# A change to a kernel

A Trainium2 kernel in Tile. Each change is traced through the code before it is run; then its result is given, and at the end why.

## The inputs

From the reference program:

~~~python
kernel_name = 'mk_decoder_postln_d2_seqx_r4_847a3f'
~~~

The reference program's inputs, by name, type and shape:

~~~text
x: float32 [16, 128, 512]
ctx_512: float32 [16, 128, 128]
L0_attn_wq: float32 [512, 512]
L0_attn_bq: float32 [512]
L0_attn_wk: float32 [128, 512]
L0_attn_bk: float32 [128]
L0_attn_wv: float32 [128, 512]
L0_attn_bv: float32 [128]
L0_attn_wo: float32 [512, 512]
L0_attn_bo: float32 [512]
L0_xattn_Wq: float32 [2048, 512]
L0_xattn_w_kc_q: float32 [16, 128, 384]
L0_xattn_w_kc_kv: float32 [16, 128, 128]
L0_xattn_W_qr: float32 [16, 384, 64]
L0_xattn_W_kr: float32 [16, 128, 64]
L0_xattn_Wo: float32 [512, 2048]
L0_ffn_w1: float32 [1408, 512]
L0_ffn_w2: float32 [1408, 512]
L0_ffn_w3: float32 [512, 1408]
L1_attn_Wqkv: float32 [512, 1536]
L1_attn_bqkv: float32 [1536]
L1_attn_Wout: float32 [512, 512]
L1_attn_bout: float32 [512]
L1_attn_slopes: float32 [16]
L1_xattn_Wq: float32 [512, 512]
L1_xattn_Wkv_expand: float32 [1024, 128]
L1_xattn_Wout: float32 [512, 512]
L1_ffn_gate_weight: float32 [8, 512]
L1_ffn_gate_up_weights: float32 [8, 704, 512]
L1_ffn_down_weights: float32 [8, 512, 352]
L1_ffn_shared_gate_up: float32 [1408, 512]
L1_ffn_shared_down: float32 [512, 704]
~~~

## The kernel

This version passes the check below. Parts that the changes do not touch are left out, as marked.

~~~python
import math
from contextlib import ExitStack
import numpy as np
import concourse.bass as bass
import concourse.tile as tile
from concourse import mybir
from concourse._compat import with_exitstack
from concourse.bass_types import dram_disjoint_views
from concourse.masks import make_identity
F32 = mybir.dt.float32
F32R = mybir.dt.float32r
AF = mybir.ActivationFunctionType
ALU = mybir.AluOpType
AX = mybir.AxisListType
P = 128
NB = 16
D = 512
KC = D // P
H = 16
HD = 32
KV = 4
DC = 128
R = 64
DCQ = 384
F0 = 1408
NF0 = F0 // P
NP = 8
PW = D * F0 // P // NP
E = 8
FE = 352
NX = E + 2
ECH = (128, 128, 96)
RAW = D + DCQ + 3 * R + DC + D
EW = KC * 2 * FE + 3 * D
NT = 2 * NB + E - 1
NEG = -1.0e30
EPS = 1e-5
@with_exitstack
def decoder_kernel(ctx: ExitStack, tc: tile.TileContext, a: dict, out: bass.AP):
    nc = tc.nc
    const = ctx.enter_context(tc.tile_pool(name="const", bufs=1))
    xp = ctx.enter_context(tc.tile_pool(name="x", bufs=1))
    small = ctx.enter_context(tc.tile_pool(name="small", bufs=6))
    dram = ctx.enter_context(tc.tile_pool(name="dram", bufs=1, space=bass.MemoryType.DRAM))
    class Banks:
        guard = None
        def share(self, **banks):
            self.close()
            self.guard = tc.tile_pool(
                name="psum", bufs=1, space=bass.MemoryType.PSUM, reuse_waits="tile"
            )
            self.pool, self.banks = self.guard.__enter__(), banks
        def close(self):
            if self.guard is not None:
                self.guard.__exit__(None, None, None)
    psum = Banks()
    def bank(tag, shape, name):
        return psum.pool.tile(shape, F32, tag=tag, name=name, bufs=psum.banks[tag])
    psum.share(mm=2, sc=4, pt=2)
    ident = const.tile([P, P], F32, tag="ident", name="ident")
    make_identity(nc, ident)
    nhalf = const.tile([P, 1], F32, tag="nhalf", name="nhalf")
    nc.gpsimd.memset(nhalf, -0.5)
    ones = const.tile([P, P], F32, tag="ones", name="ones")
    nc.gpsimd.memset(ones, 1.0)
    def load_const(name, shape, src, pool=const):
        t = pool.tile(shape, F32, tag=name, name=name)
        nc.sync.dma_start(t, src)
        return t
    x = [xp.tile([P, D], F32, tag=f"x{b}", name=f"x{b}") for b in range(NB)]
    def load_x(b0, b1):
        for b in range(b0, b1):
            nc.sync.dma_start(x[b], a["x"][b])
    def bc(t, n):
        return t.unsqueeze(1).broadcast_to([t.shape[0], n, t.shape[1]])
    def bc4(t, n):
        return t.unsqueeze(1).broadcast_to([t.shape[0], n, t.shape[1], t.shape[2]])
    def spread(t, n):
        return t.unsqueeze(2).broadcast_to([t.shape[0], t.shape[1], n])
    def statistics(b, engine=nc.gpsimd):
        st = small.tile([P, 6], F32, tag="st", name="st")
        nc.vector.bn_stats(st, x[b])
        mv = small.tile([P, 2], F32, tag="mv", name="mv")
        nc.vector.bn_aggr(mv, st)
        ve = small.tile([P, 1], F32, tag="ve", name="ve")
        engine.tensor_scalar(ve, mv[:, 1:2], EPS, None, ALU.add)
        rstd = small.tile([P, 1], F32, tag="rstd", name="rstd")
        nc.gpsimd.tensor_tensor(rstd, ve, nhalf, ALU.pow)
        return mv[:, 0:1], rstd
    def layernorm(b):
        mean, rstd = statistics(b)
        nc.vector.tensor_scalar(x[b], x[b], mean, rstd, ALU.subtract, ALU.mult)
    def transpose_x(xT, b, at):
        tr = bank("mm", [P, KC, P], "tr")
        for k in range(KC):
            nc.tensor.transpose(tr[:, k, :], x[b][:, k * P : (k + 1) * P], ident)
        nc.scalar.copy(xT[:, :, at : at + P], tr)
    def chain(tasks, name, pairs, then):
        got = {}
        def one(n, lhsT, rhs):
            if n == 0:
                got["p"] = bank("mm", [P, D], name)
            nc.tensor.matmul(got["p"], lhsT=lhsT, rhs=rhs, start=(n == 0), stop=(n == len(pairs) - 1))
            if n == len(pairs) - 1:
                then(got["p"])
        for n, (lhsT, rhs) in enumerate(pairs):
            tasks.append((0.86, lambda n=n, lhsT=lhsT, rhs=rhs: one(n, lhsT, rhs)))
    def project_out(oT, wo, b):
        po = bank("mm", [P, D], "po")
        for c in range(KC):
            nc.tensor.matmul(po, lhsT=oT[:, c, :], rhs=wo[:, c, :], start=(c == 0), stop=(c == KC - 1))
        nc.vector.tensor_tensor(x[b], x[b], po, ALU.add)
        layernorm(b)
    class Pipeline:
        def __init__(self, lags):
            self.lags, self.items, self.n = lags, [], 0
        def step(self):
            for stage, lag in sorted(enumerate(self.lags), key=lambda s: s[1]):
                i = self.n - lag
                if 0 <= i < len(self.items):
                    self.items[i][stage]()
            self.n += 1
        def push(self, stages):
            self.items.append(stages)
            self.step()
        def drain(self):
            for _ in range(max(self.lags)):
                self.step()
    class Softmax:
        def __init__(self, pool, sc, mask, p=None):
            self.pool, self.sc, self.mask, self.p = pool, sc, mask, p
        def start(self):
            src = self.sc
            if self.mask is not None:
                src = self.pool.tile([P, 4, P], F32, tag="t", name="t", bufs=3)
                nc.vector.tensor_tensor(src, self.sc, bc(self.mask, 4), ALU.add)
            nmx = small.tile([P, 4], F32, tag="nmx", name="nmx")
            nc.vector.tensor_reduce(nmx, src, axis=AX.X, op=ALU.max, negate=True)
            self.sm = small.tile([P, 4], F32, tag="sm", name="sm")
            if self.p is None:
                self.p = self.pool.tile([P, 4, P], F32, tag="p", name="p", bufs=5)
# ... lines 142 to 145 left out
        def finish(self):
            rs = small.tile([P, 4], F32, tag="rs", name="rs")
            nc.vector.reciprocal(rs, self.sm)
            nc.gpsimd.tensor_tensor(self.p, self.p, spread(rs, P), ALU.mult)
        def turn(self):
            pt = bank("pt", [P, 4, P], "pt")
            for j in range(4):
                nc.tensor.transpose(pt[:, j, :], self.p[:, j, :], ident)
            self.pT = self.pool.tile([P, 4, P], F32, tag="pT", name="pT", bufs=5)
            nc.vector.tensor_copy(self.pT, pt)
    class Share:
        def __init__(self, tasks, parts):
            self.tasks, self.parts, self.part, self.at, self.spent = tasks, parts, 0, 0, 0.0
            self.cost = sum(c for c, _ in tasks)
        def deal(self):
            self.part += 1
            upto = self.cost * self.part / self.parts
            while self.at < len(self.tasks) and (self.spent < upto - 0.5 or self.part >= self.parts):
                cost, run = self.tasks[self.at]
                run()
                self.spent += cost
                self.at += 1
        def rest(self):
            self.parts = self.part
            self.deal()
    def attend(pool, mask, wo, prepare, score, value):
        held = {}
        share = Share(prepare(0), 1)
        share.deal()
        late = []
        for n in range(NB + 2):
# ... lines 177 to 183 left out
            if n >= 2:
                av = bank("pt", [P, KC, P], "av")
                value(av, n - 2, [s.pT for s in held.pop(n - 2)])
                oT = pool.tile([P, KC, P], F32, tag="oT", name="oT", bufs=2)
# ... lines 188 to 200 left out
    GB = 4
    TG = GB * P
    NG = NB // GB
    p2w = tc.tile_pool(name="p2w", bufs=1, side="right")
    p2w_ = p2w.__enter__()
    wqr = p2w_.tile([P, KC, H * R], F32, tag="wqr", name="wqr")
    mT = [p2w_.tile([P, D], F32, tag=f"mT{h}", name=f"mT{h}") for h in range(H)]
    wkr = p2w_.tile([P, H * R], F32, tag="wkr", name="wkr")
    def fold(pool, i, raw, take):
        ch = pool.tile([P, 2, R], F32, tag="ch", name="ch", bufs=2)
        def inner():
            pc = bank("mm", [P, 2, R], "pc")
            for j in range(2):
                for q in range(3):
                    nc.tensor.matmul(
                        pc[:, j, :], lhsT=raw[:, j, D + q * P : D + (q + 1) * P],
                        rhs=raw[:, j, D + DCQ + q * R : D + DCQ + (q + 1) * R], start=(q == 0), stop=(q == 2),
                    )
            nc.vector.tensor_copy(ch, pc)
        def behind(j):
            o = D + DCQ + 3 * R
            pm = bank("mm", [P, D], "pm")
            nc.tensor.matmul(pm, lhsT=raw[:, j, o : o + DC], rhs=raw[:, j, o + DC : o + DC + D], start=True, stop=True)
            take(mT[2 * i + j], pm)
        def outer():
            pg = bank("mm", [P, KC, 2, R], "pg")
            for k in range(KC):
                for j in range(2):
                    nc.tensor.matmul(
                        pg[:, k, j, :], lhsT=raw[:, j, k * P : (k + 1) * P], rhs=ch[:, j, :], start=True, stop=True
                    )
            nc.vector.tensor_copy(wqr[:, :, i * P : (i + 1) * P], pg.rearrange("p k j r -> p k (j r)"))
        return [(1.4, inner), (0.86, lambda: behind(0)), (0.86, lambda: behind(1)), (1.9, outer)]
    with tc.tile_pool(name="p1", bufs=1) as p1:
        wr = p1.tile([P, KC, 640], F32, tag="wr", name="wr")
        wv = p1.tile([P, KC, P], F32, tag="wv", name="wv")
        cols = p1.tile([P, 4, 5], F32, tag="cols", name="cols")
        bv = p1.tile([P, P], F32, tag="bv", name="bv")
        bo = p1.tile([P, D], F32, tag="bo", name="bo")
        wo = p1.tile([P, KC, D], F32, tag="wo", name="wo")
        br = p1.tile([P, 5], F32, tag="br", name="br")
        b2 = p1.tile([P, 5], F32, tag="b2", name="b2")
        with tc.tile_pool(name="p1a", bufs=1, side="right") as p1a:
            rsn = p1a.tile([P, 640], F32, tag="rsn", name="rsn")
            nc.sync.dma_start(rsn, a["rope_s"].partition_broadcast(P))
            rc = p1a.tile([P, 640], F32, tag="rc", name="rc")
            nc.sync.dma_start(rc, a["rope_c"].partition_broadcast(P))
            w = p1a.tile([P, KC, 640], F32, tag="w", name="w")
# ... lines 249 to 258 left out
            for c in range(5):
                at = slice(c * P, (c + 1) * P)
                t1 = p1a.tile([P, KC, 4, 2, 16], F32, tag="t1", name="t1", bufs=2)
# ... lines 262 to 276 left out
        LATE = H // 2 - 2
# ... lines 278 to 280 left out
        rawp = tc.tile_pool(name="raw", bufs=2, side="right", reuse_waits="tile")
        rawp_ = rawp.__enter__()
        def folds(i0, i1):
            tasks = []
            for i in range(i0, i1):
                raw = rawp_.tile([P, 2, RAW], F32, tag="raw", name=f"raw{i}")
                nc.sync.dma_start(raw, a["l0x_raw"][i].rearrange("p (h n) -> p h n", h=2))
                tasks += fold(p1, i, raw, nc.scalar.copy)
            return tasks
        groups = {}
        def prepare(g):
            if g == NG:
                return folds(2, LATE)
            xT = p1.tile([P, KC, TG], F32, tag="xT", name="xT")
            qkT = p1.tile([P, 5, TG], F32, tag="qkT", name="qkT", bufs=2)
            v = p1.tile([P, GB, P], F32, tag="v", name="v", bufs=2)
            groups[g] = qkT, v
            tasks = []
            def turn(i):
                transpose_x(xT, g * GB + i, i * P)
                nc.gpsimd.tensor_tensor(x[g * GB + i], x[g * GB + i], bo, ALU.add)
# ... lines 302 to 308 left out
            def values_in(i):
                if i == 0:
                    got["pv"] = bank("mm", [P, GB, P], "pv")
                for k in range(KC):
                    nc.tensor.matmul(
                        got["pv"][:, i, :], lhsT=xT[:, k, i * P : (i + 1) * P], rhs=wv[:, k, :],
                        start=(k == 0), stop=(k == KC - 1),
                    )
                if i == GB - 1:
                    nc.vector.tensor_tensor(v, got["pv"], bc(bv, GB), ALU.add)
            tasks += [(0.93, lambda i=i: values_in(i)) for i in range(GB)]
            return tasks + (folds(g - 2, g - 1) if g >= 2 else [])
        def score(sc, n):
            qkT = groups[n // GB][0]
            toks = slice(n % GB * P, (n % GB + 1) * P)
            for j in range(4):
                for c in range(KV):
                    rows = slice(c * HD, (c + 1) * HD)
                    nc.tensor.matmul(sc[c][:, j, :], lhsT=qkT[rows, j, toks], rhs=qkT[rows, 4, toks], start=True, stop=True)
        def value(av, n, pT):
            v = groups[n // GB][1]
            for c in range(KV):
                rows = slice(c * HD, (c + 1) * HD)
                nc.tensor.matmul(av[rows], lhsT=v[:, n % GB, rows], rhs=pT[c], start=True, stop=True)
        attend(p1, mask1, wo, prepare, score, value)
        rawp.__exit__(None, None, None)
    pre_pool = tc.tile_pool(name="pre", bufs=2, reuse_waits="tile")
    pre = pre_pool.__enter__()
    class Ternary:
        def __init__(self, pool):
            self.pool, self.w, self.part, self.th = pool, {}, {}, {}
        def load(self, n, q, pool):
            raw = pool.tile([P, PW], F32, tag="piece", name="piece", bufs=2)
            nc.sync.dma_start(raw, a[f"l0f_w{n + 1}"][:, q * PW : (q + 1) * PW])
            return raw
        def add(self, n, q):
            raw = self.load(n, q, self.pool)
            if q == 0:
                self.part[n] = self.pool.tile([P, NP], F32, tag="part", name="part", bufs=2)
# ... lines 348 to 350 left out
            if q == NP - 1:
                one = small.tile([P, 1], F32, tag="one", name="one")
# ... lines 353 to 355 left out
                th = const.tile([P, 2], F32, tag=f"th{n}", name=f"th{n}")
                mean = small.tile([P, 1], F32, tag="mean", name="mean")
# ... lines 358 to 361 left out
        def cut(self, n, q, pool):
            raw = self.load(n, q, pool)
            if q == 0:
                home = pre if n < 2 else pool
                self.w[n] = home.tile([P, F0 * KC], F32R, tag="pre" if n < 2 else "w3", name=f"ffn_w{n}")
            out = self.w[n][:, q * PW : (q + 1) * PW]
            nc.vector.tensor_scalar(out, raw, self.th[n][:, 1:2], None, ALU.is_lt)
            nc.vector.scalar_tensor_tensor(out, raw, self.th[n][:, 0:1], out, ALU.is_gt, ALU.subtract)
    with tc.tile_pool(name="p2", bufs=1, reuse_waits="tile") as p2:
        psum.share(mm=2, sc=2, av=4)
# ... lines 372 to 374 left out
        Q = P // 4
        dkv = dram.tile([NB, P, DC], F32, tag="dkv", name="dkv")
        hd = DC // 2
        def rotate(g):
            blocks = slice(g * GB, (g + 1) * GB)
            ct = p2.tile([P, GB, DC], F32, tag="ct", name="ct")
            nc.sync.dma_start(ct, a["ctx"][blocks].rearrange("b l d -> l b d"))
            kvr = p2.tile([P, GB, DC], F32, tag="kvr", name="kvr")
            t2 = p2.tile([P, GB, DC], F32, tag="t2", name="t2")
            nc.gpsimd.tensor_tensor(t2[:, :, 0:hd], ct[:, :, hd:DC], bc(s2[:, 0:hd], GB), ALU.mult)
            nc.gpsimd.tensor_tensor(t2[:, :, hd:DC], ct[:, :, 0:hd], bc(s2[:, hd:DC], GB), ALU.mult)
            nc.gpsimd.tensor_tensor(kvr, ct, bc(c2, GB), ALU.mult)
            nc.gpsimd.tensor_tensor(kvr, kvr, t2, ALU.add)
            nc.sync.dma_start(dkv[blocks].rearrange("b l d -> l b d"), kvr)
            return kvr
        def context(g, kvr):
            reps = []
            for i in range(GB):
                rep = p2.tile([P, 4, DC], F32, tag="rep", name="rep", bufs=GB + 1)
# ... lines 394 to 401 left out
            kvT = p2.tile([P, TG], F32, tag="kvT", name="kvT")
            nc.scalar.copy(kvT, pk.rearrange("p b l -> p (b l)"))
            xT = p2.tile([P, KC, TG], F32, tag="xT", name="xT")
# ... lines 405 to 407 left out
        def project(xT, kvT, half):
            qT = p2.tile([P, 4, TG], F32, tag="qT", name="qT")
            kT = p2.tile([P, 4, TG], F32, tag="kT", name="kT")
# ... lines 411 to 420 left out
        class Heads:
            def __init__(self, b, half, qT, kT, rep):
# ... lines 423 to 431 left out
                p = p2.tile([P, 2, 4, P], F32, tag="p", name="p", bufs=2)
                self.turned = p2.tile([P, 8, 4, Q], F32, tag="pT", name="pT", bufs=2)
# ... lines 434 to 437 left out
            def turn(self):
                p = self.p
                for par, s in enumerate(self.soft):
                    s.finish()
                    nc.vector.transpose(
                        self.turned[:, 4 * par : 4 * par + 4].rearrange("p h k q -> p (h k q)"),
                        p[:, par].rearrange("p h k -> p (h k)"),
                    )
            def values(self):
                av = [bank("av", [P, 8, Q], "av") for _ in range(4)]
                for kj in range(4):
                    for qi in range(4):
                        rows = slice(qi * Q, (qi + 1) * Q)
                        nc.tensor.matmul(
                            av[qi], lhsT=self.rep[rows, kj, :], rhs=self.turned[rows, :, kj, :],
                            start=(kj == 0), stop=(kj == 3),
                        )
                self.cc = p2.tile([P, 8, P], F32, tag="cc", name="cc", bufs=2)
                for qi in range(4):
                    nc.scalar.copy(self.cc[:, :, qi * Q : (qi + 1) * Q], av[qi])
# ... lines 458 to 472 left out
        for i in range(LATE, H // 2):
            raw = pre.tile([P, 2, RAW], F32, tag="pre", name=f"raw{i}")
# ... lines 475 to 503 left out
    psum.share(mm=2, sc=3, pt=2, av=1)
    wq4 = []
    with tc.tile_pool(name="p3", bufs=1) as p3:
        w1, w2 = (tern.w[n].rearrange("p (k f) -> p k f", k=KC) for n in range(2))
        def inputs(g):
            xh = p3.tile([P, KC, TG], F32R, tag="xh", name="xh", bufs=2)
            xl = p3.tile([P, KC, TG], F32R, tag="xl", name="xl", bufs=2)
            def one(i):
                at = slice(i * P, (i + 1) * P)
                tr = bank("mm", [P, KC, P], "tr")
                for k in range(KC):
                    nc.tensor.transpose(tr[:, k, :], x[g * GB + i][:, k * P : (k + 1) * P], ident)
                nc.scalar.copy(xh[:, :, at], tr)
                nc.vector.tensor_tensor(xl[:, :, at], tr, xh[:, :, at], ALU.subtract)
            return (xh, xl), [lambda i=i: one(i) for i in range(GB)]
        xs, todo = inputs(0)
# ... lines 520 to 524 left out
        for g in range(NG):
# ... lines 526 to 529 left out
            for f in range(NF0):
# ... lines 531 to 541 left out
                sg = p3.tile([P, TG], F32, tag="sg", name="sg", bufs=2)
                nc.scalar.activation(sg, pa, AF.Sigmoid)
                ht = p3.tile([P, TG], F32, tag="ht", name="ht", bufs=2)
                nc.vector.tensor_tensor(ht, sg, pb, ALU.mult)
                hh = p3.tile([P, TG], F32R, tag="hh", name="hh", bufs=NF0 + 1)
                nc.scalar.copy(hh, ht)
                hl = p3.tile([P, TG], F32R, tag="hl", name="hl", bufs=NF0 + 1)
# ... lines 549 to 553 left out
            else:
                for n in range(2):
                    t = pre.tile([P, 2, 3 * D], F32, tag="pre", name=f"wq4{n}")
# ... lines 557 to 569 left out
    p5w = tc.tile_pool(name="p5w", bufs=1, side="right")
    p5w_ = p5w.__enter__()
    with tc.tile_pool(name="p4", bufs=1) as p4:
        diff = load_const("diff", [P, P], a["diff_t"], p5w_)
        maskT = load_const("maskT", [P, P], a["mask_t"], p5w_)
        nsl = p4.tile([P, H], F32, tag="nsl", name="nsl")
        nc.sync.dma_start(nsl, a["l1a_slopes"].partition_broadcast(P))
        nc.vector.tensor_scalar(nsl, nsl, -1.0, None, ALU.mult)
        bcol = p4.tile([P, 8], F32, tag="bcol", name="bcol")
        nc.sync.dma_start(bcol, a["l1a_bcol"])
        bv4 = p4.tile([P, D], F32, tag="bv4", name="bv4")
        nc.sync.dma_start(bv4, a["l1a_bv"].partition_broadcast(P))
        bo4 = p4.tile([P, D], F32, tag="bo4", name="bo4")
        nc.sync.dma_start(bo4, a["l1a_bo"].partition_broadcast(P))
        dec = []
        wo4 = p5w_.tile([P, KC, D], F32, tag="wo4", name="wo4")
        nc.sync.dma_start(wo4, a["l1a_wo"])
        wqo5 = p5w_.tile([P, 2, KC, D], F32, tag="wqo5", name="wqo5")
        nc.sync.dma_start(wqo5, a["l1x_wqo"])
        wkv5 = p5w_.tile([P, 2 * D], F32, tag="wkv5", name="wkv5")
        nc.sync.dma_start(wkv5, a["l1x_wkv"])
        causal = load_const("causal", [P, P], a["causal"], p5w_)
        def load_context(g):
            ct = p5w_.tile([P, GB, DC], F32, tag="ct", name="ct", bufs=2)
            nc.sync.dma_start(ct, a["ctx"][g * GB : (g + 1) * GB].rearrange("b l d -> l b d"))
            return ct
        ct0 = load_context(0)
        psum.share(mm=2, sc=4, av=2)
        pipe = Pipeline((0, 1, 2))
        for g in range(NG):
            xT = p4.tile([P, KC, TG], F32, tag="xT", name="xT", bufs=2)
            for i in range(GB):
                transpose_x(xT, g * GB + i, i * P)
                nc.gpsimd.tensor_tensor(x[g * GB + i], x[g * GB + i], bo4, ALU.add)
            if g == 0:
                for j in range(4):
                    dj = p4.tile([P, 4, P], F32, tag=f"dec{j}", name=f"dec{j}")
                    for c in range(4):
                        h = 4 * c + j
                        nc.scalar.activation(dj[:, c, :], diff, AF.Exp, scale=nsl[:, h : h + 1])
                    nc.gpsimd.tensor_tensor(dj, dj, bc(maskT, 4), ALU.mult)
                    dec.append(dj)
            qkT = p4.tile([P, 8, TG], F32, tag="qkT", name="qkT", bufs=2)
            for c in range(8):
# ... lines 614 to 620 left out
            for i in range(GB):
# ... lines 622 to 627 left out
                v = p4.tile([P, D], F32, tag="v", name="v", bufs=6)
                nc.vector.tensor_tensor(v, pv, bv4, ALU.add)
                vs.append(v)
            for i in range(GB):
                toks = slice(i * P, (i + 1) * P)
                mine = {}
                def scores(qkT=qkT, toks=toks, mine=mine):
                    sc = [bank("sc", [P, 4, P], "sc") for _ in range(4)]
                    for c in range(4):
                        for j in range(4):
                            rows = slice(j * HD, (j + 1) * HD)
                            nc.tensor.matmul(
                                sc[j][:, c, :], lhsT=qkT[rows, 4 + c, toks], rhs=qkT[rows, c, toks],
                                start=True, stop=True,
                            )
                    mine["sT"] = []
                    for j in range(4):
                        sT = p4.tile([P, 4, P], F32, tag="sT", name="sT", bufs=8)
                        nc.vector.tensor_tensor(sT, sc[j], dec[j], ALU.mult)
                        mine["sT"].append(sT)
                def values(v=vs[i], mine=mine):
                    av = bank("av", [P, KC, P], "av")
                    for c in range(4):
                        for j in range(4):
                            h = 4 * c + j
                            nc.tensor.matmul(
                                av[j * HD : (j + 1) * HD, c, :], lhsT=v[:, h * HD : (h + 1) * HD],
                                rhs=mine["sT"][j][:, c, :], start=True, stop=True,
                            )
                    oT = p4.tile([P, KC, P], F32, tag="oT", name="oT", bufs=2)
                    nc.scalar.copy(oT, av)
                    mine["oT"] = oT
                pipe.push((scores, values, lambda mine=mine, b=g * GB + i: project_out(mine["oT"], wo4, b)))
        pipe.drain()
    pre_pool.__exit__(None, None, None)
    moe = ctx.enter_context(tc.tile_pool(name="moe", bufs=1))
    shared = []
    for n in range(2):
        t = moe.tile([P, EW], F32, tag=f"sw{n}", name=f"sw{n}")
        shared.append(t)
    slots_x = dram.tile([NT * P, D], F32, tag="slots_x", name="slots_x")
    slots_y = dram.tile([NT * P, D], F32, tag="slots_y", name="slots_y")
    with tc.tile_pool(name="p5", bufs=1) as p5:
        gate = load_const("gate", [P, KC, E], a["l1f_gate"], moe)
        irev = load_const("irev", [P, E], a["irev"], moe)
        before = moe.tile([P, P], F32, tag="before", name="before")
        nc.vector.tensor_tensor(before, maskT, ident, ALU.subtract)
        count = moe.tile([P, NB + NT + 1], mybir.dt.int32, tag="count", name="count")
        nc.gpsimd.iota(count[:, 0:NB], [[P, NB]], base=0, channel_multiplier=0)
        nc.gpsimd.iota(count[:, NB : NB + NT], [[1, NT]], base=0, channel_multiplier=0)
        nc.gpsimd.iota(count[:, NB + NT :], [[1, 1]], base=0, channel_multiplier=1)
        ramp = moe.tile([P, NB + NT + 1], F32, tag="ramp", name="ramp")
        nc.vector.tensor_copy(ramp, count)
        wq5, wo5 = wqo5[:, 0], wqo5[:, 1]
        psum.share(mm=2, sc=4, pt=2)
        groups = {}
        def prepare(g):
            if g == NG:
                return []
            ct = load_context(g) if g else ct0
            if g == 0:
                for n in range(2):
                    nc.sync.dma_start(shared[n], a["l1f_w"][E + n])
                zero = p5.tile([P, D], F32, tag="zero", name="zero")
                nc.gpsimd.memset(zero, 0.0)
                nc.sync.dma_start(
                    slots_x.rearrange("(n p) d -> p n d", p=P), zero.unsqueeze(1).broadcast_to([P, NT, D])
                )
            ctT = p5.tile([P, TG], F32, tag="ctT", name="ctT", bufs=2)
            xT = p5.tile([P, KC, TG], F32, tag="xT", name="xT", bufs=2)
            qT = p5.tile([P, KC, TG], F32, tag="qT", name="qT", bufs=2)
            kT = p5.tile([P, KC, TG], F32, tag="kT", name="kT", bufs=2)
            vs = [p5.tile([P, D], F32, tag="v", name="v", bufs=2 * GB) for _ in range(GB)]
            groups[g] = qT, kT, vs
            def turn_context():
                pk = bank("mm", [P, GB, P], "pk")
                for i in range(GB):
                    nc.tensor.transpose(pk[:, i, :], ct[:, i, :], ident)
                nc.scalar.copy(ctT, pk.rearrange("p b l -> p (b l)"))
            tasks = [(0.64, turn_context)]
            tasks += [(0.64, lambda i=i: transpose_x(xT, g * GB + i, i * P)) for i in range(GB)]
            for c in range(KC):
                cols = slice(c * P, (c + 1) * P)
                chain(
                    tasks, "pk2", [(wkv5[:, cols], ctT)], lambda pk2, c=c: nc.vector.tensor_copy(kT[:, c, :], pk2)
                )
                chain(
                    tasks, "pq", [(wq5[:, k, cols], xT[:, k, :]) for k in range(KC)],
                    lambda pq, c=c: nc.scalar.mul(qT[:, c, :], pq, 1.0 / math.sqrt(HD)),
                )
            for i in range(GB):
                chain(
                    tasks, "pv", [(ctT[:, i * P : (i + 1) * P], wkv5[:, D : 2 * D])],
                    lambda pv, i=i: nc.scalar.copy(vs[i], pv),
                )
            return tasks
        def score(sc, n):
            qT, kT, _ = groups[n // GB]
            toks = slice(n % GB * P, (n % GB + 1) * P)
            for c in range(4):
                for j in range(4):
                    rows = slice(j * HD, (j + 1) * HD)
                    nc.tensor.matmul(sc[j][:, c, :], lhsT=qT[rows, c, toks], rhs=kT[rows, c, toks], start=True, stop=True)
        def value(av, n, pT):
            v = groups[n // GB][2][n % GB]
            for c in range(4):
                for j in range(4):
                    h = 4 * c + j
                    nc.tensor.matmul(
                        av[j * HD : (j + 1) * HD, c, :], lhsT=v[:, h * HD : (h + 1) * HD], rhs=pT[j][:, c, :],
                        start=True, stop=True,
                    )
        attend(p5, causal, wo5, prepare, score, value)
    psum.share(mm=2, sc=3, pt=2, av=1)
    p5w.__exit__(None, None, None)
    GU = KC * 2 * FE
    with tc.tile_pool(name="p6", bufs=1, reuse_waits="tile") as p6:
        acts = {}
        w12 = []
        slots = []
        which = p6.tile([P, NT], mybir.dt.int32, tag="which", name="which")
        def gate_up(w):
            return w[:, 0:GU].rearrange("p (k f) -> p k f", k=KC)
        def down_w(w):
            return w[:, GU:].rearrange("p (m d) -> p m d", d=D)
        xTs = []
        for g in range(0, NG, 2):
            pair = p6.tile([P, 2, KC, TG], F32, tag="ew", name=f"xT{g}", bufs=3)
            xTs += [pair[:, 0], pair[:, 1]]
        with tc.tile_pool(name="p6a", bufs=1, side="right", reuse_waits="tile") as p6a:
# ... lines 758 to 762 left out
                for i in range(GB):
                    for k in range(KC):
                        nc.tensor.matmul(
                            pl[:, g * GB + i, :], lhsT=xT[:, k, i * P : (i + 1) * P], rhs=gate[:, k, :],
                            start=(k == 0), stop=(k == KC - 1),
                        )
            def gt(name, shape=(P, NB, E)):
                return p6a.tile(list(shape), F32, tag=name, name=name)
            lg, sc, top, eq = (gt(n) for n in ("lg", "gsc", "top", "eq"))
            m = gt("gm", (P, NB))
            nc.vector.tensor_reduce(m, pl, axis=AX.X, op=ALU.max)
            nc.vector.tensor_tensor(lg, pl, spread(m, E), ALU.subtract)
            nc.scalar.activation(sc, lg, AF.Exp)
            nc.vector.tensor_reduce(m, sc, axis=AX.X, op=ALU.add)
            nc.vector.reciprocal(m, m)
            nc.vector.tensor_tensor(sc, sc, spread(m, E), ALU.mult)
            chosen = []
            for n in range(2):
                src = (sc, top)[n]
                wn = p6.tile([P, NB], F32, tag=f"w{n}", name=f"w{n}")
                oh = gt(f"oh{n}")
                nc.vector.tensor_reduce(wn, src, axis=AX.X, op=ALU.max)
                nc.vector.tensor_tensor(eq, src, spread(wn, E), ALU.is_equal)
                nc.vector.tensor_tensor(eq, eq, bc(irev, NB), ALU.mult)
                nc.vector.tensor_reduce(m, eq, axis=AX.X, op=ALU.max)
                nc.vector.tensor_tensor(oh, eq, spread(m, E), ALU.is_equal)
                if n == 0:
                    nc.vector.scalar_tensor_tensor(top, oh, -2.0, sc, ALU.mult, ALU.add)
                w12.append(wn)
                chosen.append(oh)
            both = gt("both")
            nc.vector.tensor_tensor(both, chosen[0], chosen[1], ALU.add)
            def hidden(n, g):
                gu = gate_up(shared[n])
                act = p6.tile([P, 3, TG], F32, tag=f"act{n}{g}", name=f"act{n}{g}")
                for m_, mw in enumerate(ECH):
                    f0 = m_ * P
                    pg = bank("sc", [P, TG], "pg")
                    pu = bank("pt", [P, TG], "pu")
                    for dst, off in ((pg, f0), (pu, FE + f0)):
                        for k in range(KC):
                            nc.tensor.matmul(
                                dst[:mw], lhsT=gu[:, k, off : off + mw], rhs=xTs[g][:, k, :],
                                start=(k == 0), stop=(k == KC - 1),
                            )
                    sg = p6.tile([P, TG], F32, tag="sg", name="sg", bufs=3)
                    nc.scalar.activation(sg[:mw], pg[:mw], AF.Silu)
                    nc.vector.tensor_tensor(act[:mw, m_, :], sg[:mw], pu[:mw], ALU.mult)
                acts[n, g] = act
            hidden(0, 0)
# ... lines 813 to 815 left out
            nc.tensor.matmul(rank[:, 1].rearrange("p b e -> p (b e)"), lhsT=ones, rhs=flat, start=True, stop=True)
            place = gt("place", (P, NB + 1, E))
            nc.vector.memset(place[:, 0, :], 0.0)
            for b in range(NB):
                nc.vector.tensor_tensor(place[:, b + 1, :], place[:, b, :], rank[:, 1, b, :], ALU.add)
            full = gt("full", (P, E, NB))
            nc.vector.tensor_tensor(full, spread(place[:, NB, :], NB), bc(ramp[:, 0:NB], E), ALU.is_gt)
            first = gt("first", (P, E + 1))
            nc.vector.memset(first, 0.0)
            nc.vector.tensor_reduce(first[:, 1:], full, axis=AX.X, op=ALU.add)
            for e in range(1, E):
                nc.vector.tensor_tensor(first[:, e + 1 : e + 2], first[:, e + 1 : e + 2], first[:, e : e + 1], ALU.add)
            past = gt("past", (P, NT, E - 1))
            tiles = ramp[:, NB : NB + NT]
            nc.vector.tensor_tensor(past, spread(tiles, E - 1), bc(first[:, 1:E], NT), ALU.is_ge)
            expert = gt("expert", (P, NT))
            nc.vector.tensor_reduce(expert, past, axis=AX.X, op=ALU.add)
            nc.vector.tensor_scalar(which, expert, float(P), ramp[:, NB + NT : NB + NT + 1], ALU.mult, ALU.add)
            nc.vector.scalar_tensor_tensor(
                place[:, 0:NB, :], bc(first[:, 0:E], NB), float(P), place[:, 0:NB, :], ALU.mult, ALU.add
            )
            nc.vector.tensor_tensor(place[:, 0:NB, :], place[:, 0:NB, :], rank[:, 0], ALU.add)
            for n in range(2):
                nc.vector.tensor_tensor(eq, chosen[n], place[:, 0:NB, :], ALU.mult)
                nc.vector.tensor_reduce(m, eq, axis=AX.X, op=ALU.add)
                sl = p6.tile([P, NB], mybir.dt.int32, tag=f"slot{n}", name=f"slot{n}")
                nc.vector.tensor_copy(sl, m)
                slots.append(sl)
            views = dram_disjoint_views(slots_x, 2 * NB)
            for b in range(NB):
                for n in range(2):
                    nc.gpsimd.indirect_dma_start(
                        out=views[2 * b + n], out_offset=bass.IndirectOffsetOnAxis(ap=slots[n][:, b : b + 1], axis=0),
                        in_=x[b], in_offset=None,
                    )
        table = a["l1f_w"].rearrange("n p f -> (n p) f")
        with tc.tile_pool(name="p6r", bufs=1, side="right", reuse_waits="tile") as p6r:
            class Tile:
                def __init__(self, t):
                    self.t = t
                    self.w = p6.tile([P, EW], F32, tag="ew", name=f"ew{t}", bufs=3)
                    nc.gpsimd.indirect_dma_start(
                        out=self.w, out_offset=None, in_=table,
                        in_offset=bass.IndirectOffsetOnAxis(ap=which[:, t : t + 1], axis=0),
                    )
                    self.x = p6r.tile([P, D], F32, tag="xs", name="xs", bufs=3)
                    nc.sync.dma_start(self.x, slots_x[t * P : (t + 1) * P, :])
                def turn(self):
                    tr = bank("mm", [P, KC, P], "tr")
                    for k in range(KC):
                        nc.tensor.transpose(tr[:, k, :], self.x[:, k * P : (k + 1) * P], ident)
                    self.xT = p6r.tile([P, KC, P], F32, tag="xsT", name="xsT", bufs=2)
                    nc.scalar.copy(self.xT, tr)
                def up(self):
                    gu = gate_up(self.w)
                    pg = bank("sc", [P, FE], "rg")
                    pu = bank("sc", [P, FE], "ru")
                    for dst, off in ((pg, 0), (pu, FE)):
                        for k in range(KC):
                            nc.tensor.matmul(
                                dst, lhsT=self.xT[:, k, :], rhs=gu[:, k, off : off + FE],
                                start=(k == 0), stop=(k == KC - 1),
                            )
                    sg = p6.tile([P, FE], F32, tag="sg", name="rsg", bufs=3)
                    nc.scalar.activation(sg, pg, AF.Silu)
                    self.act = p6r.tile([P, FE], F32, tag="ract", name="ract", bufs=2)
                    nc.vector.tensor_tensor(self.act, sg, pu, ALU.mult)
                def turn_act(self):
                    tr = bank("pt", [P, 3, P], "rt")
                    for m_, mw in enumerate(ECH):
                        nc.tensor.transpose(tr[:mw, m_, :], self.act[:, m_ * P : m_ * P + mw], ident)
                    self.actT = p6r.tile([P, 3, P], F32, tag="ractT", name="ractT", bufs=2)
                    nc.vector.tensor_copy(self.actT[:, 0:2, :], tr[:, 0:2, :])
                    nc.vector.tensor_copy(self.actT[: ECH[2], 2, :], tr[: ECH[2], 2, :])
                def down(self):
                    dn = down_w(self.w)
                    po = bank("av", [P, D], "ry")
                    for m_, mw in enumerate(ECH):
                        nc.tensor.matmul(
                            po, lhsT=self.actT[:mw, m_, :], rhs=dn[:mw, m_, :], start=(m_ == 0), stop=(m_ == 2)
                        )
                    y = p6.tile([P, D], F32, tag="y", name="ry", bufs=6)
                    nc.vector.tensor_copy(y, po)
                    nc.sync.dma_start(slots_y[self.t * P : (self.t + 1) * P, :], y)
            def shared_down(tasks, b):
                g, i = divmod(b, GB)
                chain(
                    tasks, "po", [
                        (acts[n, g][:mw, m_, i * P : (i + 1) * P], down_w(shared[n])[:mw, m_, :])
                        for n in range(2) for m_, mw in enumerate(ECH)
                    ],
                    lambda po: nc.vector.tensor_tensor(x[b], x[b], po, ALU.add),
                )
            ahead = {0: Tile(0)}
            for g in range(NG):
                for n in range(2):
                    if (n, g) != (0, 0):
                        hidden(n, g)
                if g % 2:
                    ahead[len(ahead)] = Tile(len(ahead))
            EARLY = 7
            tasks = []
            for b in range(EARLY):
                shared_down(tasks, b)
            share = Share(tasks, NT)
            for step in range(NT + 2):
                if step < NT:
                    ahead[step].turn()
                if 0 <= step - 2:
                    ahead[step - 2].turn_act()
                if 0 <= step - 1 < NT:
                    ahead[step - 1].up()
                if 0 <= step - 2:
                    ahead.pop(step - 2).down()
                if 3 <= step + 2 < NT:
                    ahead[step + 2] = Tile(step + 2)
                if step < NT:
                    share.deal()
            def normalize(b, stats):
                mean, rstd = stats
                shift = small.tile([P, 1], F32, tag="shift", name="shift")
                nc.vector.tensor_scalar(shift, mean, rstd, -1.0, ALU.mult, ALU.mult)
                nc.scalar.activation(x[b], x[b], AF.Identity, bias=shift, scale=rstd)
                nc.sync.dma_start(out[b], x[b])
            norms = []
            for b in range(NB):
                if EARLY + b < NB:
                    tasks = []
                    shared_down(tasks, EARLY + b)
                    Share(tasks, 1).deal()
                for n in range(2):
                    y = p6.tile([P, D], F32, tag="y", name="yb", bufs=6)
                    nc.gpsimd.indirect_dma_start(
                        out=y, out_offset=None, in_=slots_y,
                        in_offset=bass.IndirectOffsetOnAxis(ap=slots[n][:, b : b + 1], axis=0),
                    )
                    nc.vector.scalar_tensor_tensor(x[b], y, w12[n][:, b : b + 1], x[b], ALU.mult, ALU.add)
                norms.append((b, statistics(b, nc.vector)))
                if b:
                    normalize(*norms.pop(0))
            normalize(*norms.pop(0))
    psum.close()
def _chunks(w):
    return w.reshape(-1, P, w.shape[1]).transpose(1, 0, 2)
def _constants():
    f = np.float32
    inv = f(1.0) / f(10000.0) ** (np.arange(0, HD, 2, dtype=f) / f(HD))
    ang = np.arange(H, dtype=f)[:, None] * inv[None]
    cos = np.concatenate([np.cos(ang), np.cos(ang)], 1)
    sin = np.concatenate([-np.sin(ang), np.sin(ang)], 1)
    def table(t):
        q = t.reshape(KV, KV, HD).transpose(1, 0, 2).reshape(-1) * f(HD**-0.5)
        return np.concatenate([q, t[:KV].reshape(-1)]).astype(f)
    inv2 = f(1.0) / f(10000.0) ** (np.arange(0, DC, 2, dtype=f) / f(DC))
    ang2 = np.arange(P, dtype=f)[:, None] * inv2[None]
    s2 = np.repeat(np.sin(ang2), 2, axis=1)
    s2[:, : DC // 2] *= -1
    i = np.arange(P)
    return {
        "rope_c": table(cos),
        "rope_s": table(sin),
        "rope2_c": np.repeat(np.cos(ang2), 2, axis=1).astype(f),
        "rope2_s": s2.astype(f),
        "mask_add": (i[None] <= i[:, None]).astype(f),
        "causal": np.where(i[None] <= i[:, None], f(0), f(NEG)).astype(f),
        "diff_t": np.maximum(i[None] - i[:, None], 0).astype(f),
        "mask_t": (i[None] >= i[:, None]).astype(f),
        "irev": np.tile(np.arange(E, 0, -1), (P, 1)).astype(f),
    }
def _layout(i):
    k = _constants()
    def by_group(t):
        return t.reshape(*t.shape[:-1], KV, KV, HD).swapaxes(-3, -2).reshape(t.shape)
    def halves(t):
        return t.reshape(-1, 2, HD // 2)[:, ::-1].reshape(-1)
    wqkv = np.concatenate([by_group(i["L0_attn_wq"].T), i["L0_attn_wk"].T, i["L0_attn_wv"].T], 1)
    bqk = np.concatenate([by_group(i["L0_attn_bq"]), i["L0_attn_bk"]])
# ... lines 993 to 996 left out
    for h in range(H):
        at = slice(h * P, (h + 1) * P)
        heads.append(np.concatenate([
            i["L0_xattn_Wq"][at],
            _chunks(kcq[h].T).reshape(P, -1),
            _chunks(wqr[h]).reshape(P, -1),
            kckv[h],
            i["L0_xattn_Wo"][:, at].T,
        ], 1))
    raw = np.stack([np.concatenate(heads[2 * n : 2 * n + 2], 1) for n in range(H // 2)])
    gu, dn, sgu, sdn = (
        i["L1_ffn_gate_up_weights"], i["L1_ffn_down_weights"], i["L1_ffn_shared_gate_up"], i["L1_ffn_shared_down"],
    )
    parts = [(gu[e], dn[e]) for e in range(E)]
    for s in range(2):
        at = slice(s * FE, (s + 1) * FE)
        parts.append((np.concatenate([sgu[: 2 * FE][at], sgu[2 * FE :][at]], 0), sdn[:, at]))
    ew = []
    for g, d in parts:
        rows = np.zeros((3 * P, D), np.float32)
        rows[:FE] = d.T
        ew.append(np.concatenate([_chunks(g.T).reshape(P, -1), _chunks(rows).reshape(P, -1)], 1))
    bqkv = i["L1_attn_bqkv"]
    out = {
# ... lines 1021 to 1040 left out
        "l1f_gate": _chunks(i["L1_ffn_gate_weight"].T),
        "l1f_w": np.stack(ew),
        **k,
    }
    return {n: np.ascontiguousarray(v) for n, v in out.items()}
def kernel(**inputs):
# ... lines 1047 to 1051 left out
    for name, v in laid.items():
        arrays[f"in_{name}_dram"] = v
        args[name] = nc.dram_tensor(f"in_{name}_dram", v.shape, mybir.dt.from_np(v.dtype), kind="ExternalInput").ap()
    out = nc.dram_tensor("out_0_dram", (NB, P, D), F32, kind="ExternalOutput").ap()
# ... lines 1056 to 1060 left out
~~~

## The check

Each version is built for the chip and then run in the instruction-level simulator with its race detector on. The run must end, and the outputs must be finite and agree with the reference within bounds. A version can fail by a data race, a semaphore race, a deadlock, NaN or inf, wrong values, a read of memory that it has not written, or a refusal by the build. The simulator fills memory that was never written with NaN and refuses most reads of bytes that still belong to an earlier tile. Tile gives a tile its slot at its first write; tiles of one tag take their slots in the order in which the code first writes them, while other ready work may be reordered; a deadlock over slots is found when the kernel is built. The race detector takes semaphore waits and drains, with what follows from them, as order. Queue order serves between TensorE's matmuls and transposes, except in the row-tile case below; on another engine it does not order a compute instruction's write after an earlier compute instruction's read, whatever the distance. It also counts as data races, when nothing orders them, two engines on one PSUM bank and 32-partition quadrant, reads included; two matmuls from different row tiles of one tiling mode into one bank and quadrant; and two Pool instructions in which different Q7 cores both read or both write the same 16 partitions, the cores being counted from each operand's start partition. A wait on an engine's compute instruction covers its earlier compute instructions. Most reads of SBUF or PSUM bytes last written under another tensor's name are refused, padding included.

## Change 1, to the kernel above

~~~diff
--- before.py
+++ after.py
@@ -67,7 +67,8 @@
         t = pool.tile(shape, F32, tag=name, name=name)
         nc.sync.dma_start(t, src)
         return t
-    x = [xp.tile([P, D], F32, tag=f"x{b}", name=f"x{b}") for b in range(NB)]
+    xw = [xp.tile([P, D + 4], F32, tag=f"x{b}", name=f"x{b}") for b in range(NB)]
+    x = [t[:, 2 : D + 2] for t in xw]
     def load_x(b0, b1):
         for b in range(b0, b1):
             nc.sync.dma_start(x[b], a["x"][b])
@@ -665,18 +666,21 @@
     for n in range(2):
         t = moe.tile([P, EW], F32, tag=f"sw{n}", name=f"sw{n}")
         shared.append(t)
-    slots_x = dram.tile([NT * P, D], F32, tag="slots_x", name="slots_x")
-    slots_y = dram.tile([NT * P, D], F32, tag="slots_y", name="slots_y")
+    slots_x = dram.tile([NT * P, D + 4], F32, tag="slots_x", name="slots_x")
+    choices = dram.tile([(2 * NB + NT) * P, D], F32, tag="choices", name="choices")
     with tc.tile_pool(name="p5", bufs=1) as p5:
         gate = load_const("gate", [P, KC, E], a["l1f_gate"], moe)
         irev = load_const("irev", [P, E], a["irev"], moe)
         before = moe.tile([P, P], F32, tag="before", name="before")
         nc.vector.tensor_tensor(before, maskT, ident, ALU.subtract)
-        count = moe.tile([P, NB + NT + 1], mybir.dt.int32, tag="count", name="count")
+        NC = NB + NT + 1
+        count = moe.tile([P, NC + NB + NT], mybir.dt.int32, tag="count", name="count")
         nc.gpsimd.iota(count[:, 0:NB], [[P, NB]], base=0, channel_multiplier=0)
         nc.gpsimd.iota(count[:, NB : NB + NT], [[1, NT]], base=0, channel_multiplier=0)
-        nc.gpsimd.iota(count[:, NB + NT :], [[1, 1]], base=0, channel_multiplier=1)
-        ramp = moe.tile([P, NB + NT + 1], F32, tag="ramp", name="ramp")
+        nc.gpsimd.iota(count[:, NB + NT : NC], [[1, 1]], base=0, channel_multiplier=1)
+        nc.gpsimd.iota(count[:, NC : NC + NB], [[P, NB]], base=0, channel_multiplier=1)
+        nc.gpsimd.iota(count[:, NC + NB :], [[P, NT]], base=2 * NB * P, channel_multiplier=1)
+        ramp = moe.tile([P, NC + NB + NT], F32, tag="ramp", name="ramp")
         nc.vector.tensor_copy(ramp, count)
         wq5, wo5 = wqo5[:, 0], wqo5[:, 1]
         psum.share(mm=2, sc=4, pt=2)
@@ -688,10 +692,10 @@
             if g == 0:
                 for n in range(2):
                     nc.sync.dma_start(shared[n], a["l1f_w"][E + n])
-                zero = p5.tile([P, D], F32, tag="zero", name="zero")
+                zero = p5.tile([P, D + 4], F32, tag="zero", name="zero")
                 nc.gpsimd.memset(zero, 0.0)
                 nc.sync.dma_start(
-                    slots_x.rearrange("(n p) d -> p n d", p=P), zero.unsqueeze(1).broadcast_to([P, NT, D])
+                    slots_x.rearrange("(n p) d -> p n d", p=P), zero.unsqueeze(1).broadcast_to([P, NT, D + 4])
                 )
             ctT = p5.tile([P, TG], F32, tag="ctT", name="ctT", bufs=2)
             xT = p5.tile([P, KC, TG], F32, tag="xT", name="xT", bufs=2)
@@ -745,6 +749,7 @@
         acts = {}
         w12 = []
         slots = []
+        infos = []
         which = p6.tile([P, NT], mybir.dt.int32, tag="which", name="which")
         def gate_up(w):
             return w[:, 0:GU].rearrange("p (k f) -> p k f", k=KC)
@@ -766,8 +771,8 @@
                             pl[:, g * GB + i, :], lhsT=xT[:, k, i * P : (i + 1) * P], rhs=gate[:, k, :],
                             start=(k == 0), stop=(k == KC - 1),
                         )
-            def gt(name, shape=(P, NB, E)):
-                return p6a.tile(list(shape), F32, tag=name, name=name)
+            def gt(name, shape=(P, NB, E), dt=F32):
+                return p6a.tile(list(shape), dt, tag=name, name=name)
             lg, sc, top, eq = (gt(n) for n in ("lg", "gsc", "top", "eq"))
             m = gt("gm", (P, NB))
             nc.vector.tensor_reduce(m, pl, axis=AX.X, op=ALU.max)
@@ -838,15 +843,25 @@
             for n in range(2):
                 nc.vector.tensor_tensor(eq, chosen[n], place[:, 0:NB, :], ALU.mult)
                 nc.vector.tensor_reduce(m, eq, axis=AX.X, op=ALU.add)
-                sl = p6.tile([P, NB], mybir.dt.int32, tag=f"slot{n}", name=f"slot{n}")
+                sl = gt(f"slot{n}", (P, NB), mybir.dt.int32)
                 nc.vector.tensor_copy(sl, m)
                 slots.append(sl)
+                info = gt(f"info{n}", (P, NB, 2))
+                nc.vector.tensor_copy(info[:, :, 0], w12[n])
+                nc.vector.scalar_tensor_tensor(
+                    info[:, :, 1], ramp[:, NC : NC + NB], float((n - 2) * NB * P), m, ALU.add, ALU.subtract
+                )
+                infos.append(info)
             views = dram_disjoint_views(slots_x, 2 * NB)
             for b in range(NB):
                 for n in range(2):
+                    at = D + 2 - n * (D + 2)
+                    nc.vector.tensor_copy(xw[b][:, at : at + 2], infos[n][:, b, :])
+                    at = 2 - 2 * n
                     nc.gpsimd.indirect_dma_start(
-                        out=views[2 * b + n], out_offset=bass.IndirectOffsetOnAxis(ap=slots[n][:, b : b + 1], axis=0),
-                        in_=x[b], in_offset=None,
+                        out=views[2 * b + n], element_offset=at,
+                        out_offset=bass.IndirectOffsetOnAxis(ap=slots[n][:, b : b + 1], axis=0),
+                        in_=xw[b][:, at : at + D + 2], in_offset=None,
                     )
         table = a["l1f_w"].rearrange("n p f -> (n p) f")
         with tc.tile_pool(name="p6r", bufs=1, side="right", reuse_waits="tile") as p6r:
@@ -858,12 +873,18 @@
                         out=self.w, out_offset=None, in_=table,
                         in_offset=bass.IndirectOffsetOnAxis(ap=which[:, t : t + 1], axis=0),
                     )
-                    self.x = p6r.tile([P, D], F32, tag="xs", name="xs", bufs=3)
+                    self.x = p6r.tile([P, D + 4], F32, tag="xs", name="xs", bufs=3)
                     nc.sync.dma_start(self.x, slots_x[t * P : (t + 1) * P, :])
                 def turn(self):
                     tr = bank("mm", [P, KC, P], "tr")
                     for k in range(KC):
-                        nc.tensor.transpose(tr[:, k, :], self.x[:, k * P : (k + 1) * P], ident)
+                        nc.tensor.transpose(tr[:, k, :], self.x[:, 2 + k * P : 2 + (k + 1) * P], ident)
+                    info = p6r.tile([P, 2], F32, tag="tell", name="tell", bufs=3)
+                    nc.vector.tensor_tensor(info, self.x[:, 0:2], self.x[:, D + 2 : D + 4], ALU.add)
+                    self.weight = info[:, 0:1]
+                    self.place = p6r.tile([P, 1], mybir.dt.int32, tag="place", name="place", bufs=3)
+                    own = NC + NB + self.t
+                    nc.vector.tensor_tensor(self.place, info[:, 1:2], ramp[:, own : own + 1], ALU.add)
                     self.xT = p6r.tile([P, KC, P], F32, tag="xsT", name="xsT", bufs=2)
                     nc.scalar.copy(self.xT, tr)
                 def up(self):
@@ -894,9 +915,12 @@
                         nc.tensor.matmul(
                             po, lhsT=self.actT[:mw, m_, :], rhs=dn[:mw, m_, :], start=(m_ == 0), stop=(m_ == 2)
                         )
-                    y = p6.tile([P, D], F32, tag="y", name="ry", bufs=6)
-                    nc.vector.tensor_copy(y, po)
-                    nc.sync.dma_start(slots_y[self.t * P : (self.t + 1) * P, :], y)
+                    y = p6.tile([P, D], F32, tag="y", name="ry", bufs=3)
+                    nc.vector.tensor_scalar(y, po, self.weight, None, ALU.mult)
+                    nc.gpsimd.indirect_dma_start(
+                        out=choices, out_offset=bass.IndirectOffsetOnAxis(ap=self.place, axis=0),
+                        in_=y, in_offset=None, compute_op=ALU.add,
+                    )
             def shared_down(tasks, b):
                 g, i = divmod(b, GB)
                 chain(
@@ -913,7 +937,7 @@
                         hidden(n, g)
                 if g % 2:
                     ahead[len(ahead)] = Tile(len(ahead))
-            EARLY = 7
+            EARLY = 10
             tasks = []
             for b in range(EARLY):
                 shared_down(tasks, b)
@@ -937,19 +961,20 @@
                 nc.vector.tensor_scalar(shift, mean, rstd, -1.0, ALU.mult, ALU.mult)
                 nc.scalar.activation(x[b], x[b], AF.Identity, bias=shift, scale=rstd)
                 nc.sync.dma_start(out[b], x[b])
+            rows = choices[0 : 2 * NB * P].rearrange("(n b p) d -> b p n d", n=2, p=P)
+            tasks = []
+            for b in range(EARLY, NB):
+                shared_down(tasks, b)
+            share = Share(tasks, NB - GB)
             norms = []
             for b in range(NB):
-                if EARLY + b < NB:
-                    tasks = []
-                    shared_down(tasks, EARLY + b)
-                    Share(tasks, 1).deal()
-                for n in range(2):
-                    y = p6.tile([P, D], F32, tag="y", name="yb", bufs=6)
-                    nc.gpsimd.indirect_dma_start(
-                        out=y, out_offset=None, in_=slots_y,
-                        in_offset=bass.IndirectOffsetOnAxis(ap=slots[n][:, b : b + 1], axis=0),
-                    )
-                    nc.vector.scalar_tensor_tensor(x[b], y, w12[n][:, b : b + 1], x[b], ALU.mult, ALU.add)
+                if b % GB == 0:
+                    y = p6.tile([P, GB, 2, D], F32, tag="ew", name=f"yb{b}", bufs=3)
+                nc.sync.dma_start(y[:, b % GB], rows[b])
+                if share.part < share.parts:
+                    share.deal()
+                nc.gpsimd.tensor_tensor(x[b], x[b], y[:, b % GB, 0], ALU.add)
+                nc.vector.tensor_tensor(x[b], x[b], y[:, b % GB, 1], ALU.add)
                 norms.append((b, statistics(b, nc.vector)))
                 if b:
                     normalize(*norms.pop(0))
~~~

### Trace

1. The diff, hunk by hunk.
   - `x` becomes a `[2:D+2]` slice of the new `xw` tiles `[P, D+4]`.
   - `slots_x` rows widen to 516. `slots_y` goes and `choices`, `[(2*NB+NT)*P, D]`, comes. `count` and `ramp` gain NB+NT columns from two iotas.
   - `zero` and its broadcast DMA widen to D+4.
   - `infos` is new, and `gt` takes a dtype.
   - `slot{n}` moves to p6a. `info{n}` is built. The dispatch scatters take `element_offset` and 514 columns.
   - `self.x` widens. `turn` reads it at offset 2 and makes `tell` and `place`.
   - `down` scales by the weight and scatters into `choices` with `compute_op=ALU.add`; `y` drops to 3 buffers.
   - EARLY goes from 7 to 10.
   - The tail replaces the gathers with plain loads from `choices` into tag `ew`, two adds and a `Share` of 12 parts.

2. Columns of `xw`. Are columns 0:2 or 514:516 ever read unwritten? For n=0, `at = D + 2 - n * (D + 2)` is 514, and the copy fills 514:516. Then `at = 2 - 2 * n` is 2, and the DMA reads 2:516, which is x and info0. For n=1 the copy fills 0:2 and the DMA reads 0:514, info1 and x. Each read covers written bytes. The vector write of 0:2 misses the n=0 DMA's range, so those two do not conflict. Offset 2 means 8 bytes, a multiple of the fp32 size.

3. Rows of `slots_x`. The row length is 516. For n=0, offset 2 plus 514 columns ends at 516; for n=1, 0 plus 514 ends at 514. Neither spills into another row. The two columns not scattered hold zeros from `nc.gpsimd.memset(zero, 0.0)` and the broadcast DMA, which writes all NT*P rows at full width. A chosen row is thus [0,0,x,w,loc] or [w,loc,x,0,0], and an unused row is all zero. The views come from the same tensor that the zeroing writes. How the builder joins a 516-wide view to a 514-wide source is not printed; `element_offset` is given explicitly for this, and nothing shown refuses it.

4. Index arithmetic. NC = 16+39+1 = 56. Columns 56:72 of `ramp` hold 128*b+p. Columns 72:111 hold 4096+128*t+p. `info[:, :, 1]` is (128*b+p) + (n-2)*2048 - slot. In `turn`, `own = NC + NB + self.t`, so the added value is 4096 + slot.
   - First case, n=0, b=0, p=0: 0 - 4096 - slot + 4096 + slot = 0.
   - Middle case, n=1, b=7, p=5: 901 - 2048 + 4096 = 2949, which is 2048+901.
   - Last case, n=1, b=15, p=127: 2047 + 2048 = 4095.
   - Padding row: 0 + 4096 + slot, at most 4096 + 4991 = 9087, below (32+39)*128 = 9088.
   All integers lie below 2^24, so they are exact in VectorE's fp32 arithmetic. Within one tile every index is unique, so the repeated-index hazard of an accumulating scatter does not arise.

5. Sum of the two info halves. `nc.vector.tensor_tensor(info, self.x[:, 0:2], self.x[:, D + 2 : D + 4], ALU.add)` adds zeros to the valid pair, giving weight and location. Both inputs start at partition 0, so no quadrant mismatch appears. For padding rows the weight is 0.

6. `turn` to `down` lifetimes. `tell` and `place` have 3 buffers. Tile t is turned at step t and goes down at step t+2. At step t+2 the code runs `ahead[step].turn()` before the pop, so t, t+1 and t+2 are live: three tiles for three slots. Tile t+3 needs tile t's slot only after `down(t)` is written. No cycle follows. The `y` tag with 3 buffers frees as each scatter finishes.

7. Operands in `down`. `nc.vector.tensor_scalar(y, po, self.weight, None, ALU.mult)` has one PSUM tensor input and a [P,1] SBUF scalar, which is legal. The accumulating indirect DMA goes out on gpsimd; the Trainium skill's page "DMA: Bandwidth & Descriptors" ties accumulate to SWDGE, so the engine is right.

8. Are the 39 accumulates ordered among themselves? They all name the one tensor `choices`, and Tile tracks write-after-write on it. The later `rows` loads name it too, so they wait for those writes. No unordered pair is visible.

9. What does the first accumulate find in `choices`? The same DMA page says that an accumulating DMA reads its destination and writes the sum later. The lines that name `choices` are the `dram.tile` call, the scatter with `compute_op=ALU.add`, and the `rows` view. The only zero fill targets `slots_x`. Nothing memsets `choices`, and the name is introduced by this diff, so unchanged hidden lines cannot write it. For tile 0, place 0 for instance, the operation is old value + w*y with the old value never written. The simulator's fill for that is NaN, and NaN plus a finite number is NaN. Since each of the 4096 real rows gets exactly one add, every one of them stays NaN.

10. Does that reach the output? `nc.sync.dma_start(y[:, b % GB], rows[b])` loads [P, 2, 512] of rows n*2048+b*128+p. Then `nc.gpsimd.tensor_tensor(x[b], x[b], y[:, b % GB, 0], ALU.add)` and the vector add put them into x[b], and `normalize` writes out[b]. All 16 blocks are affected, on every schedule.

11. The rest of the tail. `yb` holds 4*2*512 = 4096 elements against EW = 2816+1536 = 4352, so the `ew` slot suffices. The `Share` has 6 blocks of 6 chain tasks over 12 parts, dealt at b=0..11. Block 10 is complete after part 2, and block 15 at part 12 (b=11), each before its own statistics. Growth of `xw` is 16 bytes a tile before any padding, and `y` loses three buffers.

12. Weighing. The layout, indices, lifetimes and engines close. One certain fault remains: the accumulate onto `choices` before anything initialises it. It could be reported as a read of unwritten memory (G), but the stated behaviour for never-written bytes is the NaN fill, so the expected symptom is NaN in the scatter result and in every output block.

Verdict before the run: it produces NaN or inf (chance of passing: 6 in 100).

### Result

The version produced NaN or inf.

~~~text
NonfiniteError: choices_9083 has 131072 nan elements, 100%
~~~

## Trying a fix

Steps 9 and 10 found this. The 131072 elements match one `rows[b]` load from `choices`, 128 × 2 × 512, all NaN. Each real row needs one store, not a sum, so dropping `compute_op=ALU.add` removes the read of unwritten memory without needing a zero fill.

~~~diff
--- before.py
+++ after.py
@@ -920,5 +920,5 @@
                     nc.gpsimd.indirect_dma_start(
                         out=choices, out_offset=bass.IndirectOffsetOnAxis(ap=self.place, axis=0),
-                        in_=y, in_offset=None, compute_op=ALU.add,
+                        in_=y, in_offset=None,
                     )
             def shared_down(tasks, b):
~~~

A plain scatter overwrites instead of reading. The indices of step 4 cover rows 0 to 4095 exactly once, so every row that `rows` loads is written; padding goes to rows from 4096 up, never loaded. The order over `choices` still rests on writes to one tensor and later reads of it. What remains is a fault in the tail or the info columns that the NaN stop hid. Chance of passing: 86 in 100.

The patched version passed the check.

The pass confirms that plain scatters give every row that the tail loads its value, and that the one-tensor order over `choices` holds without the accumulate; the patched version was not run on a chip. The patch cures the fault: no read of unwritten memory remains. It gives up only the adding form of the scatter, which summed nothing, since no row is named twice. A zero fill of `choices` beside that of `slots_x` is the other place to mend.

## Why change 1 failed

An accumulating DMA reads its destination and writes the sum later (Trainium skill, the page "DMA: Bandwidth & Descriptors"), so each destination row that is read later needs a value before its first add. A plain scatter needs none.

In the kernel before the change, each of the 39 tiles stored its `slots_y` rows plainly, with `nc.sync.dma_start(slots_y[self.t * P : (self.t + 1) * P, :], y)`, so the gathers needed no initial value. A chip would be harmed too (not run): the accumulate would add to whatever HBM held, giving wrong values unless that was zero.

The trace in hindsight. The verdict before the run was right. Step 9 decided it: it listed the lines that name `choices` and found no initial write among them. Recounted: 9087 below 9088, 4096 against 4352, and 36 chain tasks dealt over 12 parts all hold. The result settles step 12's doubt between NaN and a refused read; the run stopped on `choices`, and the count matches the load that opens step 10's path, so the rest of that path to the output was not reached. Step 3 left the builder's handling of the 514-wide scatter open; the patched version keeps it unchanged and passes, so it is accepted. Step 4's indices carry the patch: each real row is named once.

To carry over. When a DMA accumulates, find what gives each destination row that is read later its starting value before the first add; if each such row is written only once and its old value is not wanted, a plain store needs no starting value.
